# A change to a kernel

A Trainium2 kernel in raw Bass. Each change is traced through the code before it is run; then its result is given, and at the end why.

## The inputs

From the reference program:

~~~python
kernel_name = 'mk_conv_seq_d4_conv_nchw16_2bd185'
~~~

The reference program's inputs, by name, type and shape:

~~~text
x: float32 [8, 16, 512, 512]
L0_conv_w1: float32 [16, 16, 3, 3]
L0_conv_b1: float32 [16]
L0_conv_w2: float32 [16, 16, 3, 3]
L0_conv_b2: float32 [16]
L1_conv_W: float32 [16, 16, 3, 3]
L1_conv_b: float32 [16]
L2_conv_alpha_param: float32 []
L2_conv_beta_param: float32 []
L3_conv_weight: float32 [16, 16, 3, 3]
L3_conv_gamma: float32 [16]
L3_conv_beta: float32 [16]
~~~

## The kernel

This version passes the check below. Parts that the changes do not touch are left out, as marked.

~~~python
import numpy as np
import concourse.bass as bass
from concourse import mybir
from contextlib import ExitStack, contextmanager
F32 = mybir.dt.float32
F32R = mybir.dt.float32r
I32 = mybir.dt.int32
ACT = mybir.ActivationFunctionType
ALU = mybir.AluOpType
AX = mybir.AxisListType
SIDE = 512
P = 128
STEPS = 10
IMAGES = 4
STACK = IMAGES * SIDE
VALID = P - 4
BLOCKS = -(-(STACK - 4) // VALID)
ITEMS = (BLOCKS + 1) // 2
INNER = SIDE - 2
# ... lines 20 to 32 left out
def surface_constants():
# ... lines 34 to 39 left out
    for t, block in enumerate(sets):
        for p in range(P):
            row = VALID * block + p
            if (p < 2 and block > 0) or p >= P - 2 or row >= STACK:
                continue
            inner = min(max(row % SIDE, 1), SIDE - 2)
            for m, kernel in enumerate(kernels):
                half = len(kernel) // 2
                for tap in range(-half, half + 1):
                    if 0 <= inner + tap < SIDE:
                        source = row - row % SIDE + inner + tap - VALID * block
                        mats[source, t, m, p] = kernel[tap + half]
    masks = np.zeros((P, 4), np.float32)
    masks[2:P - 2, 0], masks[2:P - 2, 1] = 0.7, 0.3
    masks[0:P - 2, 2], masks[0:P - 2, 3] = 0.7, 0.3
# ... lines 55 to 66 stand in the diff
        masks = sb("masks", [P, 4])
        coef = sb("coef", [P, 6])
        cst = sb("cst", [P, 4])
        u = sb("u", [P, BLOCKS, SIDE])
        xst = sb("xst", [P, 4, SIDE])
        ost = sb("ost", [P, 4, SIDE])
        hi = sb("hi", [P, 5, SIDE + 2], F32R)
        lo = sb("lo", [P, 5, SIDE + 2], F32R)
        T = {}
        for name in ("px", "ga", "gb", "rs", "cs", "g", "w", "rt", "x1", "x2", "x3", "kd", "hd"):
            T[name] = sb("t_" + name, [P, 2 if clip or name in SINGLE else 5 if name in OWN_LAST else 4, INNER])
# ... lines 78 to 81 left out
        psum = ctx.enter_context(nc.psum_tensor(tag + "psum", [P, 8, 512], F32))
# ... lines 83 to 87 left out
        S = {n: sem(n) for n in names}
        seam = [sem(f"seam{k}") for k in range(ITEMS)]
        edge = {b // 2: sem(f"edge{b}") for b in EDGE_BLOCKS}
        x_in = [sem("x_in_even"), sem("x_in_odd")]
        stored = [sem(f"stored{i}") for i in range(4)]
# ... lines 93 to 95 left out
        def place(size, k):
            first = 4 if size == 5 and k == ITEMS - 1 else 2 * (k % 2) if size > 2 else 0
# ... lines 98 to 108 left out
        def ps(q, k):
            at = banks(q, k)
# ... lines 111 to 123 left out
        block = ctx.enter_context(nc.Block())
# ... lines 125 to 127 left out
        def _(sp):
# ... lines 129 to 135 left out
            def load(g, k):
                for b in range(2 * k, 2 * k + nb(k)):
                    rows = min(P, STACK - VALID * b)
# ... lines 139 to 221 left out
        def _(act):
# ... lines 223 to 234 left out
            def step(n0, t, g, first, final):
                def ux_copy(k, n):
                    act.wait_ge(S["mm_ux"], n + 1)
                    act.wait_ge(S["w"], old("px", n, k, first))
                    nc.scalar.activation(tile("px", k), ps("ux", k), ACT.Copy).then_inc(S["px"], 1)
                def next_hi(k, n):
                    nxt = (k + 1) % ITEMS
                    split_hi(n + 1, t + (nxt == 0), nxt, first and nxt > 0)
                def uy_square(k, n):
                    act.wait_ge(S["qc" if clip else "mm_uy"], n + 1)
                    act.wait_ge(S["x1"], old("gb", n, k, first))
                    act.wait_ge(S["g"], old("gb", n, k, first))
                    nc.scalar.activation(tile("gb", k), tile("qc", k) if clip else ps("uy", k), ACT.Square).then_inc(S["gb"], 1)
                def ux_square(k, n):
                    act.wait_ge(S["px"], n + 1)
                    act.wait_ge(S["x2"], old("ga", n, k, first))
                    act.wait_ge(S["g"], old("ga", n, k, first))
                    nc.scalar.activation(tile("ga", k), tile("px", k), ACT.Square).then_inc(S["ga"], 1)
                def uxx_copy(k, n):
                    act.wait_ge(S["mm_uxx"], n + 1)
                    act.wait_ge(S["rt"], old("rs", n, k, first))
                    nc.scalar.activation(tile("rs", k), ps("uxx", k), ACT.Copy).then_inc(S["rs"], 1)
                def uxy_square(k, n):
                    act.wait_ge(S["sc" if clip else "mm_uxy"], n + 1)
                    act.wait_ge(S["num1"], old("cs", n, k, first))
                    nc.scalar.activation(tile("cs", k), tile("sc", k) if clip else ps("uxy", k), ACT.Square).then_inc(S["cs"], 1)
                def gauss_square(k, n):
                    act.wait_ge(S["g"], n + 1)
                    act.wait_ge(S["k0"], old("kd", n, k, first))
                    nc.scalar.activation(tile("kd", k), tile("g", k), ACT.Square, bias=cst[:, 0:1]).then_inc(S["kd1"], 1)
                def gauss_log(k, n):
                    act.wait_ge(S["kd1"], n + 1)
                    nc.scalar.activation(tile("kd", k), tile("kd", k), ACT.Ln, bias=cst[:, 2:3]).then_inc(S["kd2"], 1)
                def gauss_exp(k, n):
                    act.wait_ge(S["kd2"], n + 1)
                    nc.scalar.activation(tile("kd", k), tile("kd", k), ACT.Exp, scale=-1.0).then_inc(S["rk"], 1)
                def mean_log(k, n):
                    act.wait_ge(S["g"], n + 1)
                    act.wait_ge(S["h0"], old("hd", n, k, first))
                    nc.scalar.activation(tile("hd", k), tile("g", k), ACT.Ln, bias=cst[:, 1:2]).then_inc(S["hd1"], 1)
                def mean_exp(k, n):
                    act.wait_ge(S["hd1"], n + 1)
                    nc.scalar.activation(tile("hd", k), tile("hd", k), ACT.Exp, scale=1.5, bias=cst[:, 3:4]).then_inc(S["hd2"], 1)
                def mean_log2(k, n):
                    act.wait_ge(S["hd2"], n + 1)
                    nc.scalar.activation(tile("hd", k), tile("hd", k), ACT.Ln, bias=cst[:, 2:3]).then_inc(S["hd3"], 1)
                def mean_exp2(k, n):
                    act.wait_ge(S["hd3"], n + 1)
                    nc.scalar.activation(tile("hd", k), tile("hd", k), ACT.Exp, scale=-1.0).then_inc(S["rh"], 1)
                def scaled_input(k, n):
                    for j in range(nb(k)):
                        m = 2 if 2 * k + j == 0 else 0
                        s = xst[:, 2 * (k % 2) + j, :]
                        act.wait_ge(x_in[k % 2], 16 * (g * slot_uses(k % 2 * 2) + g * slot_uses(k % 2 * 2 + 1) + k - k % 2 + nb(k)))
# ... lines 289 to 309 stand in the diff
            pe.wait_ge(S["mats_r"], n_sets)
            def free(q, k, n):
                if k == 0:
                    who = {"ux": [("ux", 1), ("uy", 1)], "uy": [("uyy", 1)], "uxx": [("uxy", 1)],
                           "uyy": [("uxx", 1), ("uyy", 1)], "uxy": [("ux", 0)]}[q]
                elif k == ITEMS - 1:
                    who = {"ux": [("uxy", 2)], "uy": [("uxy", 2)], "uxx": [("uxx", 1)], "uyy": [("uxx", 1)],
                           "uxy": [("uyy", 1)]}[q]
                elif k % 2 == 0:
# ... lines 319 to 328 left out
            with pe.Fori(0, groups * STEPS) as t:
                n0 = pe.snap(t * ITEMS)
                for k in range(ITEMS):
                    n = n0 + k
                    for q in ORDER:
# ... lines 334 to 337 left out
                        for j in range(nb(k)):
# ... lines 339 to 341 left out
                            for i, (part, shift, m) in enumerate(todo):
                                last = nc.tensor.matmul(psum[:, banks(q, k) + j, 0:INNER], mats[:, mset, m, :],
# ... lines 344 to 347 left out
        def _(pool):
            pool.wait_ge(S["coefs"], 4)
            def step(n0, t, g, first, final):
# ... lines 351 to 365 left out
        def _(dve):
# ... lines 367 to 393 left out
            def step(n0, t, g, first, final):
# ... lines 395 to 401 left out
                def next_lo(k, n):
                    nxt = (k + 1) % ITEMS
                    split_lo(n + 1, t + (nxt == 0), nxt)
                def term_uxx(k, n):
                    dve.wait_ge(S["rs"], n + 1)
                    dve.wait_ge(S["x"], old("x1", n, k, first))
                    V.scalar_tensor_tensor(out=tile("x1", k), in0=tile("gb", k), scalar=1.0, in1=tile("rs", k) if clip else ps("uxx", k),
                                           op0=ALU.add, op1=ALU.mult).then_inc(S["x1"], 1)
                def terms_uyy(k, n):
# ... lines 411 to 418 left out
                def term_uxy(k, n):
# ... lines 420 to 425 left out
                def mean_sum(k, n):
                    dve.wait_ge(S["x12"], n + 1)
                    dve.wait_ge(S["x3"], n + 1)
                    V.tensor_tensor(out=tile("x3", k), in0=tile("x3", k), in1=tile("x1", k), op=ALU.add).then_inc(S["x"], 1)
                def gauss(k, n):
                    dve.wait_ge(S["num1"], n + 1)
                    dve.wait_ge(S["rk"], n + 1)
                    V.tensor_tensor(out=tile("rt", k), in0=tile("rt", k), in1=tile("kd", k), op=ALU.mult).then_inc(S["k0"], 1)
                def gauss_clip(k, n):
                    dve.wait_ge(S["k0"], n + 1)
                    V.tensor_scalar(tile("rt", k), tile("rt", k), 5.0, -5.0, ALU.min, ALU.max).then_inc(S["k1"], 1)
                def mean(k, n):
                    dve.wait_ge(S["x"], n + 1)
                    dve.wait_ge(S["rh"], n + 1)
                    V.scalar_tensor_tensor(out=tile("x3", k), in0=tile("x3", k), scalar=coef[:, 3:4], in1=tile("hd", k),
                                           op0=ALU.mult, op1=ALU.mult).then_inc(S["h0"], 1)
                def mean_clip(k, n):
                    dve.wait_ge(S["h0"], n + 1)
                    V.tensor_scalar(tile("x3", k), tile("x3", k), coef[:, 4:5], coef[:, 5:6], ALU.min, ALU.max).then_inc(S["h1"], 1)
                def both(k, n):
                    dve.wait_ge(S["h1"], n + 1)
                    dve.wait_ge(S["k1"], n + 1)
                    V.scalar_tensor_tensor(out=tile("x3", k), in0=tile("rt", k), scalar=coef[:, 2:3], in1=tile("x3", k),
                                           op0=ALU.mult, op1=ALU.add).then_inc(S["d"], 1)
                def both_clip(k, n):
                    dve.wait_ge(S["d"], n + 1)
                    V.tensor_scalar(tile("x3", k), tile("x3", k), 1.0, -1.0, ALU.min, ALU.max).then_inc(S["d1"], 1)
                def update(k, n):
# ... lines 454 to 459 left out
                def side_columns(k, n):
                    dve.wait_ge(S["un"], n + 1)
                    rows = u[:, 2 * k:2 * k + nb(k), :]
                    V.tensor_copy(rows[:, :, 0:SIDE:SIDE - 1], rows[:, :, 1:SIDE - 1:SIDE - 3]).then_inc(S["u"], 1)
                def output(k, n):
                    for j in range(nb(k)):
# ... lines 466 to 468 left out
                        done = g * BLOCKS + b
                        dve.wait_ge(S["u"], n + 1)
                        dve.wait_ge(S["x3s"], done + 1)
                        dve.wait_ge(stored[slot], 16 * (g * slot_uses(slot) + k // 2))
                        V.scalar_tensor_tensor(out=o, in0=u[:, b, :], scalar=masks[:, m:m + 1], in1=xst[:, slot, :],
                                               op0=ALU.mult, op1=ALU.add).then_inc(S["out"], 1)
                        dve.wait_ge(S["out"], done + 1)
                        V.tensor_reduce(peak[:, bass.ds(g * BLOCKS + b, 1)], o, AX.X, ALU.max,
                                        apply_absolute_value=True).then_inc(S["peak"], 1)
                if clip:
                    for k in range(ITEMS):
                        n = n0 + k
                        clipped("px", "ux", n, k, ["w", "ga"])
                        clipped("qc", "uy", n, k, ["w", "gb"])
                        next_lo(k, n)
                        product_uxuy(k, n)
                        clipped("rs", "uxx", n, k, ["rt", "x1"])
                        dve.wait_ge(S["gb"], n + 1)
                        term_uxx(k, n)
# ... lines 488 to 519 stand in the diff
        self.semaphore = semaphore
        self.nc, self.name, self.src, self.dst, self.zeros, self.taps, self.batches = nc, name, src, dst, zeros, taps, batches
        self.bias, self.center, self.cst, self.peak, self.stats = bias, center, cst, peak, stats
        self.per_step, self.magic, self.gain, self.shift = per_step, magic, gain, shift
        with ExitStack() as self.ctx:
            self.xin = self.sb("xin", [P, 2, 2, UNIT, SIDE + 2], self.in_dt)
# ... lines 526 to 538 stand in the diff
    def sem(self, name):
        return self.semaphore(f"{self.name}_{name}")
    def sems(self, name):
# ... lines 542 to 622 stand in the diff
        self.out = self.sb("out", [P, 2, UNIT, SIDE])
        self.bank_read = self.done
# ... lines 625 to 689 stand in the diff
        self.bank_read, self.measured = self.done, self.sems("measured")
# ... lines 691 to 697 stand in the diff
    def vector(self, dve):
        self.pads(self.xin)
        def body(i, h):
            dve.wait_ge(self.done[h], i + 1)
            self.nc.vector.tensor_reduce(self.peak[:, bass.ds(2 * i + h, 1)], self.out[:, h], AX.XY, ALU.max,
# ... lines 703 to 708 stand in the diff
        self.scaled, self.rounded = self.sems("scaled"), self.sems("rounded")
        self.input_read, self.operand_ready, self.ready_each = self.scaled, self.rounded, 1
        if self.dst is not None:
            self.out = self.sb("out", [P, 2, UNIT, SIDE])
# ... lines 713 to 750 stand in the diff
    made = []
    def sem(name):
        made.append(nc.alloc_semaphore(name))
        return made[-1]
    yield sem
    nc.clear_and_free_semaphores(made)
    nc.all_engine_barrier()
def surface_either_way(nc, bound, u_in, u_out, mats, masks, alpha, beta, peak, groups):
    far = nc.values_load(bound[0:1, 0:1], min_val=0, max_val=1)
    with nc.If(far):
        with phase(nc) as sem:
            surface_phase(nc, sem, u_in, u_out, mats, masks, alpha, beta, peak, groups, True)
    with nc.Else():
        with phase(nc) as sem:
            surface_phase(nc, sem, u_in, u_out, mats, masks, alpha, beta, peak, groups, False)
def network(nc, x, w1, w2, w_posit, w_quant, vectors, alpha, beta, zeros, zeros16, average, mats, masks, out,
            batches=BATCH):
    shape = [BATCH, CH, SIDE, SIDE]
# ... lines 769 to 772 left out
    groups = batches * CH // IMAGES
    flat = lambda t: t.rearrange("b c r w -> (b c r) w")
    TAPS_SHAPE = [P, 2, 3, P]
    with ExitStack() as ctx:
        sb = lambda name, shp, dt=F32: ctx.enter_context(nc.sbuf_tensor(name, shp, dt))
        vec = sb("vec", [P, 5])
        cst = sb("cst", [P, 4])
        rates = sb("rates", [P, 2])
        avg = sb("avg", [P, P])
        scale = sb("scale", [P, 16])
# ... lines 783 to 795 stand in the diff
            taps_p = hb("taps_p", TAPS_SHAPE, BF16)
            tmp = [hb(f"tmp{i}", TAPS_SHAPE) for i in range(4)]
            with phase(nc) as sem:
                cleared, w_loaded, chain, reduced, w_peak = (sem(f"weights_{n}") for n in ("cleared", "loaded", "chain", "reduced", "peak"))
                with nc.Block() as block:
# ... lines 801 to 808 stand in the diff
                        sp.dma_start(avg[:], average).then_inc(w_loaded, 16)
                    @block.gpsimd
                    def _(pool):
                        pool.wait_ge(w_peak, 1)
                        nc.gpsimd.partition_all_reduce(scale[:, 1:2], scale[:, 0:1], P, bass.bass_isa.ReduceOp.max).then_inc(reduced, 1)
                    @block.vector
                    def _(dve):
                        V = nc.vector
                        for tile in (taps1, taps2, tapsp, tapsf):
                            V.memset(tile[:], 0.0).then_inc(cleared, 1)
                        for i, v in enumerate((-63.5 * 2 ** 23, MAGIC, 1e-5, 0.0)):
                            last = V.memset(cst[:, i:i + 1], v)
                        last.then_inc(cleared, 1)
                        dve.wait_ge(w_loaded, n_weights)
                        z, ki, po, sc = tmp
# ... lines 824 to 826 left out
                        V.tensor_scalar(ki[:].bitcast(I32), z[:].bitcast(I32), 24, None, ALU.logical_shift_right).then_inc(chain, 1)
                        dve.wait_ge(chain, 5)
                        V.tensor_scalar(po[:].bitcast(I32), po[:], 146.0 * 2 ** 23, 150.5 * 2 ** 23, ALU.add, ALU.min).then_inc(chain, 1)
                        V.tensor_scalar(sc[:].bitcast(I32), z[:].bitcast(I32), 0x7F800000, None, ALU.bitwise_and).then_inc(chain, 1)
                        dve.wait_ge(chain, 7)
                        V.scalar_tensor_tensor(out=sc[:], in0=po[:], scalar=-1.0, in1=sc[:], op0=ALU.add, op1=ALU.mult).then_inc(chain, 1)
                        dve.wait_ge(chain, 8)
                        V.tensor_tensor(out=z[:], in0=z[:], in1=sc[:], op=ALU.add).then_inc(chain, 1)
                        dve.wait_ge(chain, 9)
                        V.tensor_tensor(out=z[:], in0=z[:], in1=sc[:], op=ALU.subtract).then_inc(chain, 1)
                        dve.wait_ge(chain, 10)
                        V.scalar_tensor_tensor(out=taps_p[:], in0=z[:], scalar=0.5, in1=tapsp[:], op0=ALU.mult, op1=ALU.mult).then_inc(chain, 1)
                        V.tensor_reduce(scale[:, 0:1], tapsf[:, 0], AX.XY, ALU.max, apply_absolute_value=True).then_inc(w_peak, 1)
                        dve.wait_ge(reduced, 1)
                        V.tensor_scalar(scale[:, 2:3], scale[:, 1:2], 1.0 / 127.0, None, ALU.mult).then_inc(chain, 1)
# ... lines 842 to 848 left out
                    def _(act):
                        z, ki, po, sc = tmp
# ... lines 851 to 858 left out
                ReluConv(nc, sem, "relu", x, hidden, zeros, taps1, batches, bias=vec[:, 0:1])
# ... lines 860 to 862 left out
                BiasConv(nc, sem, "bias", posits, surface, zeros16, taps_p, batches, bias=vec[:, 2:3], peak=peak)
        with phase(nc) as sem:
            u_peak, u_all, u_bound = (sem(f"bound_{n}") for n in ("peak", "all", "done"))
            with nc.Block() as block:
                @block.gpsimd
                def _(pool):
# ... lines 869 to 871 left out
                def _(dve):
# ... lines 873 to 885 left out
        with phase(nc) as sem:
            v_peak, v_all, chain = (sem(f"step_{n}") for n in ("peak", "all", "chain"))
            with nc.Block() as block:
                @block.gpsimd
                def _(pool):
# ... lines 891 to 901 left out
        with ExitStack() as tail:
            tb = lambda name, shp, dt=F32: tail.enter_context(nc.sbuf_tensor(name, shp, dt))
# ... lines 904 to 908 left out
            with phase(nc) as sem:
                chain, averaged, root = (sem(f"mean_{n}") for n in ("chain", "averaged", "root"))
                with nc.psum_tensor("mean_ps", [P, 2], F32) as mean_ps, nc.Block() as block:
# ... lines 912 to 945 left out
                QuantConv(nc, sem, "last", smoothed, out, zeros, taps_q, batches, per_step=scale[:, 7:8], magic=cst[:, 1:2],
                          gain=fin[:, 10:11], shift=fin[:, 11:12])
# ... lines 948 to 972 left out
~~~

## The check

Each version is built for the chip and then run in the instruction-level simulator with its race detector on. The run must end, and the outputs must be finite and agree with the reference within bounds. A version can fail by a data race, a semaphore race, a deadlock, NaN or inf, wrong values, a read of memory that it has not written, or a refusal by the build. The simulator fills memory that was never written with NaN and refuses most reads of bytes that still belong to an earlier tile.

## Change 1, to the kernel above

~~~diff
--- before.py
+++ after.py
@@ -55,12 +55,10 @@
     return mats.reshape(P, -1), masks
 def surface_phase(nc, semaphore, u_in, u_out, mats_in, masks_in, alpha_in, beta_in, peak, groups, clip):
     ctx = ExitStack()
-    sb = lambda name, shape, dt=F32: ctx.enter_context(nc.sbuf_tensor(f"{name}{int(clip)}", shape, dt))
-    tag = f"c{int(clip)}_"
-    made = {}
+    sb = lambda name, shape, dt=F32: ctx.enter_context(nc.sbuf_tensor(f"flow_{name}_{int(clip)}", shape, dt))
+    tag = "bounded_" if clip else "free_"
     def sem(name):
-        made[name] = semaphore(tag + name)
-        return made[name]
+        return semaphore(tag + name)
     with ctx:
         n_sets = 1 + len(EDGE_BLOCKS)
         mats = sb("mats", [P, n_sets, N_MAT, P], F32R)
@@ -289,21 +287,50 @@
                         nc.scalar.activation(s, s, ACT.Copy, scale=masks[:, m + 1:m + 2]).then_inc(S["x3s"], 1)
                 if clip:
                     for k in range(ITEMS):
-                        for part in (next_hi, uy_square, ux_square, uxy_square,
-                                     gauss_square, gauss_log, gauss_exp, mean_log, mean_exp, mean_log2, mean_exp2):
-                            part(k, n0 + k)
+                        item = (k, n0 + k)
+                        next_hi(*item)
+                        uy_square(*item)
+                        ux_square(*item)
+                        uxy_square(*item)
+                        gauss_square(*item)
+                        gauss_log(*item)
+                        gauss_exp(*item)
+                        mean_log(*item)
+                        mean_exp(*item)
+                        mean_log2(*item)
+                        mean_exp2(*item)
                         if final:
-                            scaled_input(k, n0 + k)
+                            scaled_input(*item)
                     return
                 for k in range(ITEMS + final):
-                    now = (k, n0 + k) if k < ITEMS else None
                     before = ((k - 1) % ITEMS, n0 + k - 1) if k or not first else None
-                    for part, item in ((gauss_square, before), (ux_copy, now), (mean_log, before), (next_hi, now),
-                                       (gauss_log, before), (uy_square, now), (mean_exp, before), (ux_square, now),
-                                       (gauss_exp, before), (uxx_copy, now), (mean_log2, before), (mean_exp2, before),
-                                       (scaled_input, before if final and k else None), (uxy_square, now)):
-                        if item:
-                            part(*item)
+                    if before:
+                        gauss_square(*before)
+                    if k < ITEMS:
+                        ux_copy(k, n0 + k)
+                    if before:
+                        mean_log(*before)
+                    if k < ITEMS:
+                        next_hi(k, n0 + k)
+                    if before:
+                        gauss_log(*before)
+                    if k < ITEMS:
+                        uy_square(k, n0 + k)
+                    if before:
+                        mean_exp(*before)
+                    if k < ITEMS:
+                        ux_square(k, n0 + k)
+                    if before:
+                        gauss_exp(*before)
+                    if k < ITEMS:
+                        uxx_copy(k, n0 + k)
+                    if before:
+                        mean_log2(*before)
+                        mean_exp2(*before)
+                    if final and k:
+                        scaled_input(*before)
+                    if k < ITEMS:
+                        uxy_square(k, n0 + k)
             steps_of(act, step)
         @block.tensor
         def _(pe):
@@ -488,32 +515,57 @@
                         clipped("tc", "uyy", n, k, ["rt", "x2"])
                         terms_uyy(k, n)
                         clipped("sc", "uxy", n, k, ["cs", "x3"])
-                        for part in (term_uxy, mean_sum, gauss, mean, gauss_clip, mean_clip, both, both_clip, update, side_columns):
-                            part(k, n)
+                        term_uxy(k, n)
+                        mean_sum(k, n)
+                        gauss(k, n)
+                        mean(k, n)
+                        gauss_clip(k, n)
+                        mean_clip(k, n)
+                        both(k, n)
+                        both_clip(k, n)
+                        update(k, n)
+                        side_columns(k, n)
                         if final:
                             output(k, n)
                     return
                 for k in range(ITEMS + final):
-                    now = (k, n0 + k) if k < ITEMS else None
                     before = ((k - 1) % ITEMS, n0 + k - 1) if k or not first else None
-                    for part, item in ((next_lo, now), (product_uxuy, now), (term_uxx, now), (terms_uyy, now),
-                                       (gauss, before), (mean, before), (gauss_clip, before), (mean_clip, before),
-                                       (term_uxy, now), (both, before), (mean_sum, now), (update, before),
-                                       (side_columns, before), (output, before if final and k else None)):
-                        if item:
-                            part(*item)
+                    if k < ITEMS:
+                        next_lo(k, n0 + k)
+                        product_uxuy(k, n0 + k)
+                        term_uxx(k, n0 + k)
+                        terms_uyy(k, n0 + k)
+                    if before:
+                        gauss(*before)
+                        mean(*before)
+                        gauss_clip(*before)
+                        mean_clip(*before)
+                    if k < ITEMS:
+                        term_uxy(k, n0 + k)
+                    if before:
+                        both(*before)
+                    if k < ITEMS:
+                        mean_sum(k, n0 + k)
+                    if before:
+                        update(*before)
+                        side_columns(*before)
+                    if final and k:
+                        output(*before)
             steps_of(dve, step)
 BF16 = mybir.dt.bfloat16
 BATCH, CH = 8, 16
 ROWS = P // CH
-UNIT = 2
-UNITS = SIDE // (ROWS * UNIT)
+UNIT = 4
+STEP = ROWS * UNIT
+UNITS = SIDE // STEP
 PAIRS = UNITS // 2
 EDGE = 2 * CH
+SHIFTS = (1, 0, 2)
 MAGIC = 1.5 * 2.0 ** 23
 class Conv:
     in_dt = F32
-    extra_loads = 0
+    spread = True
+    stores = 16 * UNIT
     sync_stores = True
     def __init__(self, nc, semaphore, name, src, dst, zeros, taps, batches=BATCH,
                  bias=None, center=None, cst=None, peak=None, stats=None, per_step=None, magic=None, gain=None, shift=None):
@@ -526,13 +578,18 @@
             self.psum = self.ctx.enter_context(nc.psum_tensor(f"{name}_psum", [P, 2, UNIT, SIDE], F32))
             self.padded, self.loaded, self.products = self.sem("padded"), self.sems("loaded"), self.sems("products")
             self.bank_read, self.done, self.stored = self.sems("bank_read"), self.sems("done"), self.sems("stored")
-            self.operand, self.operand_ready, self.ready_each = self.xin, self.loaded, 16 * UNIT * (3 + self.extra_loads)
+            self.loads = 16 * (UNIT + 3)
+            self.operand, self.operand_ready, self.ready_each = self.xin, self.loaded, self.loads
+            if self.spread:
+                self.spreads = self.sems("spreads")
+                self.operand_ready, self.ready_each = self.spreads, len(SHIFTS) - 1
             self.input_read = self.products
             self.make()
             self.block = self.ctx.enter_context(nc.Block())
             self.block.sync(self.sync)
             self.block.tensor(self.tensor)
             self.block.scalar(self.scalar)
+            self.block.gpsimd(self.gpsimd)
             self.block.vector(self.vector)
     def sb(self, name, shape, dt=F32):
         return self.ctx.enter_context(self.nc.sbuf_tensor(f"{self.name}_{name}", shape, dt))
@@ -542,81 +599,120 @@
         return [self.sem(name + "0"), self.sem(name + "1")]
     def make(self):
         pass
-    def rows_of(self, t, b, first, n):
-        return t[bass.ds(b, 1), :, bass.ds(first, n), :].rearrange("a c r w -> (a r) c w")
-    def load_more(self, sp, b, r0, h, j):
+    def tile_rows(self, t, b, row):
+        return t[bass.ds(b, 1), :, bass.ds(row, ROWS), :].rearrange("a c r w -> (a r) c w")
+    def edge_rows(self, b, row, n):
+        return self.src[bass.ds(b, 1), :, bass.ds(row, n, ROWS), :].rearrange("a c j w -> (a c) j w")
+    def load_more(self, sp, i, b, row, h):
         pass
     def sync(self, sp):
-        xin, src, loaded = self.xin, self.src, self.loaded
+        xin, loaded = self.xin, self.loaded
         sp.wait_ge(self.padded, 2)
-        step = ROWS * UNIT
         def unit(i, b, row, h, first=False, last=False):
             sp.wait_ge(self.input_read[h], i)
-            self.wait_more(sp, i, h)
             for j in range(UNIT):
-                r0 = row + ROWS * j
-                sp.dma_start(xin[:, h, 0, j, 1:SIDE + 1], self.rows_of(src, b, r0, ROWS)).then_inc(loaded[h], 16)
-                top = self.zeros if first and j == 0 else self.rows_of(src, b, r0 - 1, 1)
-                sp.dma_start(xin[0:CH, h, 1, j, 1:SIDE + 1], top).then_inc(loaded[h], 16)
-                low = self.zeros if last and j == UNIT - 1 else self.rows_of(src, b, r0 + ROWS, 1)
-                sp.dma_start(xin[CH:EDGE, h, 1, j, 1:SIDE + 1], low).then_inc(loaded[h], 16)
-                self.load_more(sp, b, r0, h, j)
+                sp.dma_start(xin[:, h, 0, j, 1:SIDE + 1], self.tile_rows(self.src, b, row + ROWS * j)).then_inc(loaded[h], 16)
+            for j, n in ((0, 1), (1, UNIT - 1)) if h == 0 else ((0, UNIT),):
+                rows = self.zeros if first and j == 0 else self.edge_rows(b, row - 1 + ROWS * j, n)
+                sp.dma_start(xin[0:CH, h, 1, j:j + n, 1:SIDE + 1], rows).then_inc(loaded[h], 16)
+            for j, n in ((0, UNIT - 1), (UNIT - 1, 1)) if h == 1 else ((0, UNIT),):
+                rows = self.zeros if last and j > 0 else self.edge_rows(b, row + ROWS * (j + 1), n)
+                sp.dma_start(xin[CH:EDGE, h, 1, j:j + n, 1:SIDE + 1], rows).then_inc(loaded[h], 16)
         def output(i, b, row, h):
             if self.dst is not None and self.sync_stores:
                 self.store(sp, i, b, row, h)
-        with sp.Fori(0, self.batches) as b:
+        def image(b, first_image):
             i0 = sp.snap(b * PAIRS)
-            for h in range(2):
-                unit(i0, b, h * step, h, first=(h == 0))
+            unit(i0, b, 0, 0, first=True)
+            if not first_image:
+                self.load_more(sp, i0 - 1, b - 1, SIDE - STEP, 1)
+                output(i0 - 1, b - 1, SIDE - 2 * STEP, 0)
+            unit(i0, b, STEP, 1)
+            self.load_more(sp, i0, b, 0, 0)
+            if not first_image:
+                output(i0 - 1, b - 1, SIDE - STEP, 1)
             with sp.Fori(1, PAIRS - 1) as i:
-                row = sp.snap(2 * step * i)
-                for h in range(2):
-                    output(i0 + i - 1, b, row + (h - 2) * step, h)
-                    unit(i0 + i, b, row + h * step, h)
-            row = SIDE - 2 * step
-            for h in range(2):
-                output(i0 + PAIRS - 2, b, row + (h - 2) * step, h)
-                unit(i0 + PAIRS - 1, b, row + h * step, h, last=(h == 1))
-            for h in range(2):
-                output(i0 + PAIRS - 1, b, row + h * step, h)
+                row = sp.snap(2 * STEP * i)
+                unit(i0 + i, b, row, 0)
+                self.load_more(sp, i0 + i - 1, b, row - STEP, 1)
+                output(i0 + i - 1, b, row - 2 * STEP, 0)
+                unit(i0 + i, b, row + STEP, 1)
+                self.load_more(sp, i0 + i, b, row, 0)
+                output(i0 + i - 1, b, row - STEP, 1)
+            i, row = i0 + (PAIRS - 1), SIDE - 2 * STEP
+            unit(i, b, row, 0)
+            self.load_more(sp, i - 1, b, row - STEP, 1)
+            output(i - 1, b, row - 2 * STEP, 0)
+            unit(i, b, row + STEP, 1, last=True)
+            self.load_more(sp, i, b, row, 0)
+            output(i - 1, b, row - STEP, 1)
+        image(0, True)
+        if self.batches > 1:
+            with sp.Fori(1, self.batches) as b:
+                image(b, False)
+        b, i = self.batches - 1, self.batches * PAIRS - 1
+        self.load_more(sp, i, b, SIDE - STEP, 1)
+        for h in range(2):
+            output(i, b, SIDE - (2 - h) * STEP, h)
         if self.dst is not None:
             for h in range(2):
-                sp.wait_ge(self.stored[h], 16 * UNIT * self.batches * PAIRS)
-    def wait_more(self, sp, i, h):
-        pass
+                sp.wait_ge(self.stored[h], self.stores * self.batches * PAIRS)
     def store(self, eng, i, b, row, h):
         eng.wait_ge(self.done[h], i + 1)
         for j in range(UNIT):
-            eng.dma_start(self.rows_of(self.dst, b, row + ROWS * j, ROWS), self.out[:, h, j, :]).then_inc(self.stored[h], 16)
+            eng.dma_start(self.tile_rows(self.dst, b, row + ROWS * j), self.out[:, h, j]).then_inc(self.stored[h], 16)
     def units_and_stores(self, act, body):
         with act.Fori(0, self.batches) as b:
             with act.Fori(0, PAIRS) as pair:
                 i = act.snap(b * PAIRS + pair)
                 for h in range(2):
                     body(i, h)
-                    self.store(act, i, b, act.snap((2 * pair + h) * (ROWS * UNIT)), h)
+                    self.store(act, i, b, act.snap((2 * pair + h) * STEP), h)
     def units(self, eng, body):
         with eng.Fori(0, self.batches * PAIRS) as i:
             for h in range(2):
                 body(i, h)
+    def units_staggered(self, eng, body):
+        n = self.batches * PAIRS
+        body((0, 0), None)
+        with eng.Fori(0, n - 1) as i:
+            body((i, 1), (i, 0))
+            body((i + 1, 0), (i, 1))
+        body((n - 1, 1), (n - 1, 0))
+        body(None, (n - 1, 1))
     def tensor(self, pe):
+        mm = self.nc.tensor.matmul
         def body(i, h):
             pe.wait_ge(self.operand_ready[h], self.ready_each * (i + 1))
             pe.wait_ge(self.bank_read[h], i)
             for j in range(UNIT):
-                for s, k in ((0, P), (1, EDGE)):
+                for kw in range(3):
+                    mm(self.psum[:, h, j, :], self.taps[:, 0, kw, :], self.operand[:, h, 0, j, kw:kw + SIDE],
+                       start=(kw == 0), stop=False)
+                if self.spread:
+                    n = EDGE * len(SHIFTS)
+                    last = mm(self.psum[:, h, j, :], self.taps[0:n, 1, 0, :], self.operand[0:n, h, 1, j, 1:SIDE + 1],
+                              start=False, stop=True)
+                else:
                     for kw in range(3):
-                        last = self.nc.tensor.matmul(self.psum[:, h, j, :], self.taps[0:k, s, kw, :],
-                                                     self.operand[0:k, h, s, j, kw:kw + SIDE],
-                                                     start=(s == 0 and kw == 0), stop=(s == 1 and kw == 2))
+                        last = mm(self.psum[:, h, j, :], self.taps[:, 1, kw, :],
+                                  self.operand[:, h, 1, j, kw:kw + SIDE], start=False, stop=(kw == 2))
             last.then_inc(self.products[h], 1)
         self.units(pe, body)
     def pads(self, tile):
         self.nc.vector.memset(tile[:, :, 1, :, :], 0.0).then_inc(self.padded, 1)
         self.nc.vector.memset(tile[:, :, 0, :, 0:SIDE + 2:SIDE + 1], 0.0).then_inc(self.padded, 1)
+    def spread_edges(self, eng, copy, i, h):
+        eng.wait_ge(self.loaded[h], self.loads * (i + 1))
+        for place, kw in enumerate(SHIFTS):
+            if place:
+                copy(self.xin[EDGE * place:EDGE * (place + 1), h, 1, :, 1:SIDE + 1],
+                     self.xin[0:EDGE, h, 1, :, kw:kw + SIDE]).then_inc(self.spreads[h], 1)
     def vector(self, dve):
         self.pads(self.xin)
     def scalar(self, act):
+        pass
+    def gpsimd(self, pool):
         pass
 class ReluConv(Conv):
     def make(self):
@@ -625,65 +721,125 @@
     def scalar(self, act):
         def body(i, h):
             act.wait_ge(self.products[h], i + 1)
-            act.wait_ge(self.stored[h], 16 * UNIT * i)
+            act.wait_ge(self.stored[h], self.stores * i)
             self.nc.scalar.activation(self.out[:, h], self.psum[:, h], ACT.Relu, bias=self.bias).then_inc(self.done[h], 1)
         self.units(act, body)
+    def vector(self, dve):
+        self.pads(self.xin)
+        self.units(dve, lambda i, h: self.spread_edges(dve, self.nc.vector.tensor_copy, i, h))
 class PositConv(Conv):
-    extra_loads = 1
     sync_stores = False
     def make(self):
         sb = self.sb
         self.x = sb("x", [P, 2, UNIT, SIDE])
-        self.z, self.sign, self.ki, self.po, self.sc = (sb(n, [P, 2, UNIT, SIDE]) for n in ("z", "sign", "ki", "po", "sc"))
+        self.z, self.po, self.sc = (sb(n, [P, 2, UNIT, SIDE]) for n in ("z", "po", "sc"))
+        self.sign = sb("sign", [P, 2, UNIT, SIDE], BF16)
         self.out = sb("out", [P, 2, UNIT, SIDE], BF16)
         self.steps = {n: self.sems(n) for n in ("y", "sg", "z", "zc", "k", "ak", "po", "sc", "mg", "r1", "r2")}
         self.bank_read = self.steps["y"]
-    def load_more(self, sp, b, r0, h, j):
-        sp.dma_start(self.x[:, h, j, :], self.rows_of(self.center, b, r0, ROWS)).then_inc(self.loaded[h], 16)
-    def wait_more(self, sp, i, h):
+        self.x_loaded = self.sems("x_loaded")
+    def load_more(self, sp, i, b, row, h):
         sp.wait_ge(self.steps["z"][h], i)
         sp.wait_ge(self.steps["sg"][h], i)
+        for j in range(UNIT):
+            sp.dma_start(self.x[:, h, j], self.tile_rows(self.center, b, row + ROWS * j)).then_inc(self.x_loaded[h], 16)
     def scalar(self, act):
         A = self.nc.scalar.activation
         S = self.steps
-        def body(i, h):
+        def signs(i, h):
             y = self.x[:, h]
             act.wait_ge(S["y"][h], i + 1)
             act.wait_ge(self.done[h], i)
             A(self.z[:, h], y, ACT.Abs, scale=2.0).then_inc(S["z"][h], 1)
             A(self.sign[:, h], y, ACT.Sign).then_inc(S["sg"][h], 1)
             act.wait_ge(S["k"][h], i + 1)
-            A(self.po[:, h], self.ki[:, h].bitcast(I32), ACT.Abs, scale=float(2 ** 23), bias=self.cst[:, 0:1]).then_inc(S["ak"][h], 1)
-        self.units_and_stores(act, body)
+            po = self.po[:, h]
+            A(po, po.bitcast(I32), ACT.Abs, scale=float(2 ** 23), bias=self.cst[:, 0:1]).then_inc(S["ak"][h], 1)
+        def spread(i, h):
+            self.spread_edges(act, lambda to, rows: A(to, rows, ACT.Copy), i, h)
+        def image(b, first, last):
+            i0 = b * PAIRS
+            def pair_of(i, row, more):
+                signs(i, 1)
+                if more:
+                    spread(i + 1, 1)
+                self.store(act, i, b, row, 0)
+            signs(i0, 0)
+            spread(i0 + 1, 0)
+            if not first:
+                self.store(act, i0 - 1, b - 1, SIDE - STEP, 1)
+            with act.Fori(0, PAIRS - 2) as pair:
+                i, row = i0 + pair, act.snap(pair * (2 * STEP))
+                pair_of(i, row, True)
+                signs(i + 1, 0)
+                spread(i + 2, 0)
+                self.store(act, i, b, row + STEP, 1)
+            i, row = i0 + (PAIRS - 2), SIDE - 4 * STEP
+            pair_of(i, row, True)
+            signs(i + 1, 0)
+            if not last:
+                spread(i + 2, 0)
+            self.store(act, i, b, row + STEP, 1)
+            i, row = i0 + (PAIRS - 1), SIDE - 2 * STEP
+            pair_of(i, row, not last)
+            if last:
+                self.store(act, i, b, row + STEP, 1)
+        spread(0, 0)
+        spread(0, 1)
+        if self.batches > 1:
+            image(0, True, False)
+        if self.batches > 2:
+            with act.Fori(1, self.batches - 1) as b:
+                image(b, False, False)
+        image(self.batches - 1, self.batches == 1, True)
     def vector(self, dve):
         V = self.nc.vector
         S = self.steps
         self.pads(self.xin)
-        def body(i, h):
-            z, ki, po, sc, y = self.z[:, h], self.ki[:, h], self.po[:, h], self.sc[:, h], self.x[:, h]
+        def total(i, h):
+            y = self.x[:, h]
             dve.wait_ge(self.products[h], i + 1)
+            dve.wait_ge(self.x_loaded[h], 16 * UNIT * (i + 1))
             V.scalar_tensor_tensor(out=y, in0=self.psum[:, h], scalar=self.bias, in1=y, op0=ALU.add, op1=ALU.add).then_inc(S["y"][h], 1)
+        def exponent(i, h):
+            z, po, sc = self.z[:, h], self.po[:, h], self.sc[:, h]
             dve.wait_ge(S["z"][h], i + 1)
             V.tensor_scalar(z, z, 2.0 ** -11, 2.0 ** 13, ALU.max, ALU.min).then_inc(S["zc"][h], 1)
             dve.wait_ge(S["zc"][h], i + 1)
-            V.tensor_scalar(ki.bitcast(I32), z.bitcast(I32), 24, None, ALU.logical_shift_right).then_inc(S["k"][h], 1)
+            dve.wait_ge(S["mg"][h], i)
+            V.tensor_scalar(po.bitcast(I32), z.bitcast(I32), 24, None, ALU.logical_shift_right).then_inc(S["k"][h], 1)
+            dve.wait_ge(S["r2"][h], i)
             V.tensor_scalar(sc.bitcast(I32), z.bitcast(I32), 0x7F800000, None, ALU.bitwise_and).then_inc(S["sc"][h], 1)
+        def constant(i, h):
+            z, po, sc = self.z[:, h], self.po[:, h], self.sc[:, h]
             dve.wait_ge(S["ak"][h], i + 1)
             V.tensor_scalar(po.bitcast(I32), po, 146.0 * 2 ** 23, 150.5 * 2 ** 23, ALU.add, ALU.min).then_inc(S["po"][h], 1)
             dve.wait_ge(S["po"][h], i + 1)
             dve.wait_ge(S["sc"][h], i + 1)
             V.scalar_tensor_tensor(out=sc, in0=po, scalar=-1.0, in1=sc, op0=ALU.add, op1=ALU.mult).then_inc(S["mg"][h], 1)
+        def rounded(i, h):
+            z, sc = self.z[:, h], self.sc[:, h]
             dve.wait_ge(S["mg"][h], i + 1)
             V.tensor_tensor(out=z, in0=z, in1=sc, op=ALU.add).then_inc(S["r1"][h], 1)
             dve.wait_ge(S["r1"][h], i + 1)
             V.tensor_tensor(out=z, in0=z, in1=sc, op=ALU.subtract).then_inc(S["r2"][h], 1)
             dve.wait_ge(S["r2"][h], i + 1)
             dve.wait_ge(S["sg"][h], i + 1)
-            dve.wait_ge(self.stored[h], 16 * UNIT * i)
+            dve.wait_ge(self.stored[h], self.stores * i)
             V.scalar_tensor_tensor(out=self.out[:, h], in0=z, scalar=0.5, in1=self.sign[:, h], op0=ALU.mult, op1=ALU.mult).then_inc(self.done[h], 1)
-        self.units(dve, body)
+        def body(now, before):
+            if now:
+                total(*now)
+            if before:
+                constant(*before)
+            if now:
+                exponent(*now)
+            if before:
+                rounded(*before)
+        self.units_staggered(dve, body)
 class BiasConv(Conv):
     in_dt = BF16
+    spread = False
     sync_stores = False
     def make(self):
         self.out = self.sb("out", [P, 2, UNIT, SIDE])
@@ -691,7 +847,7 @@
     def scalar(self, act):
         def body(i, h):
             act.wait_ge(self.products[h], i + 1)
-            act.wait_ge(self.stored[h], 16 * UNIT * i)
+            act.wait_ge(self.stored[h], self.stores * i)
             act.wait_ge(self.measured[h], i)
             self.nc.scalar.activation(self.out[:, h], self.psum[:, h], ACT.Identity, bias=self.bias).then_inc(self.done[h], 1)
         self.units_and_stores(act, body)
@@ -703,6 +859,7 @@
                                          apply_absolute_value=True).then_inc(self.measured[h], 1)
         self.units(dve, body)
 class QuantConv(Conv):
+    spread = False
     def make(self):
         self.t = self.sb("t", [P, 2, 2, UNIT, SIDE + 2])
         self.operand = self.sb("q", [P, 2, 2, UNIT, SIDE + 2], BF16)
@@ -713,38 +870,44 @@
             self.bank_read = self.sems("relu")
     def scalar(self, act):
         A = self.nc.scalar.activation
-        last = self.batches * PAIRS
         def scale(i, h):
-            act.wait_ge(self.loaded[h], self.loads_each * (i + 1))
+            act.wait_ge(self.loaded[h], self.loads * (i + 1))
             act.wait_ge(self.rounded[h], i)
             A(self.t[:, h], self.xin[:, h], ACT.Identity, scale=self.per_step, bias=self.magic).then_inc(self.scaled[h], 1)
-        def body(i, h):
-            scale(i, h)
-            if self.dst is not None:
-                act.wait_ge(self.products[h], i + 1)
-                act.wait_ge(self.stored[h], 16 * UNIT * i)
-                A(self.out[:, h], self.psum[:, h], ACT.Relu, scale=self.gain, bias=self.shift).then_inc(self.bank_read[h], 1)
-        self.units(act, body)
-    loads_each = 16 * UNIT * 3
+        def relu(i, h):
+            act.wait_ge(self.products[h], i + 1)
+            act.wait_ge(self.stored[h], self.stores * i)
+            A(self.out[:, h], self.psum[:, h], ACT.Relu, scale=self.gain, bias=self.shift).then_inc(self.bank_read[h], 1)
+        def body(now, before):
+            if now:
+                scale(*now)
+            if before and self.dst is not None:
+                relu(*before)
+        self.units_staggered(act, body)
     def vector(self, dve):
         V = self.nc.vector
         self.pads(self.xin)
-        def body(i, h):
+        def whole(i, h):
             dve.wait_ge(self.scaled[h], i + 1)
             dve.wait_ge(self.products[h], i)
             V.tensor_scalar(self.operand[:, h], self.t[:, h], MAGIC, None, ALU.subtract).then_inc(self.rounded[h], 1)
-            if self.dst is None:
-                dve.wait_ge(self.products[h], i + 1)
-                for j in range(UNIT):
-                    at = bass.ds(6 * (2 * UNIT * i + UNIT * h + j), 6)
-                    last = V.bn_stats(self.stats[:, at], self.psum[:, h, j, :])
-                last.then_inc(self.bank_read[h], 1)
-            else:
-                dve.wait_ge(self.bank_read[h], i + 1)
-                V.tensor_scalar(self.out[:, h], self.out[:, h], 6.0, None, ALU.min).then_inc(self.done[h], 1)
-        self.units(dve, body)
-CONVS = ("w1", "w2", "W", "weight")
-STEP_ROWS = ((0, "b1"), (1, "b2"), (2, "b"), (3, "gamma"), (4, "beta"))
+        def statistics(i, h):
+            dve.wait_ge(self.products[h], i + 1)
+            for j in range(UNIT):
+                at = bass.ds(6 * (2 * UNIT * i + UNIT * h + j), 6)
+                last = V.bn_stats(self.stats[:, at], self.psum[:, h, j, :])
+            last.then_inc(self.bank_read[h], 1)
+        def bound(i, h):
+            dve.wait_ge(self.bank_read[h], i + 1)
+            V.tensor_scalar(self.out[:, h], self.out[:, h], 6.0, None, ALU.min).then_inc(self.done[h], 1)
+        def body(now, before):
+            if now:
+                whole(*now)
+            if before and self.dst is None:
+                statistics(*before)
+            elif before:
+                bound(*before)
+        self.units_staggered(dve, body)
 LIMIT, RATES = 9.8, 0.199
 @contextmanager
 def phase(nc):
@@ -783,13 +946,20 @@
         far = sb("far", [P, 1], I32)
         peak = sb("peak", [P, BLOCKS * BATCH * CH // IMAGES])
         taps_q = sb("taps_q", TAPS_SHAPE, BF16)
-        def banded(sp, tile, w, done):
+        def banded(sp, tile, w, spread, done):
             for o in range(ROWS):
                 for r in range(max(o - 1, 0), min(o + 2, ROWS)):
                     sp.dma_start(tile[CH * r:CH * (r + 1), 0, :, CH * o:CH * (o + 1)], w[r - o + 1]).then_inc(done, 16)
-            sp.dma_start(tile[0:CH, 1, :, 0:CH], w[0]).then_inc(done, 16)
-            sp.dma_start(tile[CH:EDGE, 1, :, P - CH:P], w[2]).then_inc(done, 16)
-        n_weights = 4 * 16 * (3 * ROWS) + 4 * 16
+            if spread:
+                for place, kw in enumerate(SHIFTS):
+                    at = EDGE * place
+                    sp.dma_start(tile[at:at + CH, 1, 0, 0:CH], w[0][:, kw, :]).then_inc(done, 16)
+                    sp.dma_start(tile[at + CH:at + EDGE, 1, 0, P - CH:P], w[2][:, kw, :]).then_inc(done, 16)
+            else:
+                sp.dma_start(tile[0:CH, 1, :, 0:CH], w[0]).then_inc(done, 16)
+                sp.dma_start(tile[CH:EDGE, 1, :, P - CH:P], w[2]).then_inc(done, 16)
+        n_own, n_spread, n_plain = 3 * ROWS - 2, 2 * len(SHIFTS), 2
+        n_weights = 16 * (4 * n_own + 2 * n_spread + 2 * n_plain + 4)
         with ExitStack() as head:
             hb = lambda name, shp, dt=F32: head.enter_context(nc.sbuf_tensor(name, shp, dt))
             taps1, taps2, tapsp, tapsf = (hb(n, TAPS_SHAPE) for n in ("taps1", "taps2", "tapsp", "tapsf"))
@@ -801,8 +971,8 @@
                     @block.sync
                     def _(sp):
                         sp.wait_ge(cleared, 4)
-                        for tile, w in ((taps1, w1), (taps2, w2), (tapsp, w_posit), (tapsf, w_quant)):
-                            banded(sp, tile, w, w_loaded)
+                        for tile, w, spread in ((taps1, w1, True), (taps2, w2, True), (tapsp, w_posit, False), (tapsf, w_quant, False)):
+                            banded(sp, tile, w, spread, w_loaded)
                         sp.dma_start(vec[:], vectors).then_inc(w_loaded, 16)
                         for i, rate in enumerate((alpha, beta)):
                             sp.dma_start(rates[:, i:i + 1], rate.rearrange("(a b) -> a b", a=1).to_broadcast([P, 1])).then_inc(w_loaded, 16)
~~~

### Trace

1. Hunks in order.
 - Surface phase: tensor and semaphore names change, and the `made` dict goes. The ScalarE and VectorE part lists are unrolled.
 - Conv constants: `UNIT` 2→4, `STEP`=32, `UNITS`=16, `PAIRS`=8, `SHIFTS`.
 - Conv: `loads`, `spreads`, edge DMAs, SP order, stores, matmul shapes, `units_staggered`.
 - ReluConv: VectorE spreads edges.
 - PositConv: `ki` folds into `po`, `sign` becomes BF16, `x_loaded` is new, and both engines' orders are staggered.
 - BiasConv and QuantConv: counts, staggering. `CONVS` and `STEP_ROWS` are removed.
 - Weights: `banded` gains `spread`, and `n_weights` is recounted.

2. Surface unrolling. ScalarE old order: gauss_square, ux_copy, mean_log, next_hi, gauss_log, uy_square, mean_exp, ux_square, gauss_exp, uxx_copy, mean_log2, mean_exp2, scaled_input, uxy_square. The new lines give the same order. The VectorE list also matches, with `output` under `final and k`. At k=0 with `first`, `before` is None in both forms. Same instructions.

3. Load counts. For h=0, tops (0,1),(1,3) and lows (0,4): 4+2+1=7 DMAs. For h=1, tops (0,4) and lows (0,3),(3,1): also 7. `self.loads = 16 * (UNIT + 3)` = 112. Agreed on both halves.

4. Edge indices. Top of tile j is `row - 1 + ROWS*j`; the low row is `row + ROWS*(j+1)`. Last unit, row 480: (0,3) gives 488, 496, 504, and j=3 takes zeros. First unit: j=0 takes zeros, then 7, 15, 23. Middle, i=3, h=1, row 224: tops 223..247, lows 232, 240, 248, then 256. All lie inside 512. Does `zeros` fit a [16,1,512] destination? The old main load already joined an [8,16,512] source to a [128,512] destination, so equal element counts are accepted by that DMA call.

5. Spread arithmetic. `xin[32:64,..,1:513] = xin[0:32,..,0:512]` for kw=0 and `xin[64:96] = xin[0:32,..,2:514]` for kw=2; place 0 is kw=1. The taps put `w[0][:,kw,:]` and `w[2][:,kw,:]` at `EDGE*place` in slot [1,0]. One K=96 matmul over 1:513 therefore sums the three shifts. Columns 0 and 513 come from `pads`, and SP's `wait_ge(self.padded, 2)` precedes every load, so `loaded` carries the memset's order on. Input and output start at different quadrants but each copy has one tensor input, so the Trainium skill's VectorE page's hang condition (two SBUF inputs) cannot arise.

6. Can a spread for unit i+1 overwrite what PE reads for i? The spread waits `loaded[h]` ≥ 112(i+2); those loads wait `input_read` = `products[h]` ≥ i+1. Closed. PE waits only `spreads` ≥ 2(i+1), but the spreading engine had waited for all 112, which covers slot 0 too.

7. Unspread convs now use all 128 rows of slot 1. BiasConv: rows 32..127 of `xin` are zeroed by `pads`. QuantConv: `t` becomes magic there and `operand` zero, since both are written whole. `taps_p` is written over its whole tile from cleared `tapsp`. The `taps_q` write is left out; its tile is full shape, and the old matmul read just rows 0:32 of its slot 1. Nothing printed leaves those rows out, so this stays a small doubt.

8. Weights. Own blocks 3·8−2=22. `n_weights` = 16(88+12+4+4) = 1728; DMAs: two tiles of 28, two of 24, plus vec, two rates, avg: 108. Equal.

9. PSUM. [P,2,4,512] F32 is 16 KiB, all eight banks; each j has one 2 KiB bank. PE waits `bank_read[h]` ≥ i before rewriting half h. Relu, Bias and Quant read only behind `products[h]`. The last of four matmuls increments, and the Trainium skill says MATMULs complete in order. Closed.

10. SP order. Loop i=1: unit(1,0) row 64, load_more(0,1) row 32, output(0,0) row 0, unit(1,1) row 96, load_more(1,0) row 64, output(0,1) row 32. Tail: i=7, then across images i0−1 with rows 448 and 480 of b−1; the end stores those rows of the last image. Each unit is stored once: 64·64=4096, matching `self.stores * batches * PAIRS`.

11. Posit start, as a deadlock question. ScalarE: spread(0,0), spread(0,1), signs(0,0). VectorE total(0,0) needs `x_loaded[0]` 64, issued after unit(0,1), with no blocked wait. signs(0,0) waits `k`; exponent(0,0) follows in the same VectorE body. Then spread(1,0) needs unit(1,0), behind `products[0]`≥1, met. signs(0,1) needs load_more(0,1), issued after unit(1,0). constant(0,0) has `ak`, rounded(0,0) has `sg`, so store(0,0) proceeds. load_more(1,0) waits `z`,`sg`≥1, both met, which frees total(1,0). Middle trips repeat this.

12. Posit ends. Loop pairs 0..5 reach signs(6,0), spread(7,0); pair 6 gives signs(6,1), spread(7,1), signs(7,0), spread(8,0) unless last; pair 7 gives signs(7,1), spread(8,1) unless last. Image 1 starts signs(8,0), spread(9,0), then stores (7,1). No unit is skipped or doubled.

13. Posit buffers. `po` gets the shift after `mg`≥i, its last reader. `sc` waits `r2`≥i. `z` and `sign` are rewritten after `done`≥i. `x` is reloaded after `z` and `sg`. `out` waits `stored`≥64i. `sign` in BF16 holds exact ±1 and 0. The in-place int-to-float Abs is elementwise on equal 4-byte elements. All covered.

14. Quant staggering. relu(1,0) needs `stored[0]`≥64; SP output(0,0) needs bound(0,0), run in VectorE body((0,1),(0,0)). scale(1,1) needs unit(1,1), issued before output(0,1). No cycle. Statistics columns: 8i+4h+j reaches 511, as before. BiasConv `peak` columns now end at 127; the reader's lines are left out.

15. Space. Posit holds 32896+16384+49152+8192+8192 = 114816 bytes plus about 30 KiB, well under the limit.

16. `sp.snap(b * PAIRS)` now receives a plain 0 in `image(0, True)`. Whether that is accepted is not printed. The removed names `CONVS` and `STEP_ROWS` have no printed use.

17. Forecast. No fault was met in the printed lines. The riskiest new access is the spread write into partitions 32..95 of `xin`, closed by `eng.wait_ge(self.loaded[h], self.loads * (i + 1))` behind `products`. Remaining doubt is a build refusal over unseen names or `snap` of an integer.

Verdict before the run: it passes the check (chance of passing: 80 in 100).

### Result

The version passed the check.

## Why change 1 passed

A near version deadlocked:

~~~text
DeadlockException: Deadlock detected!
simulate(): machine quiescent with 6 timeline(s) still parked — deadlock:
  Core 0: ACT waits for DVE, DVE waits for ACT.
  The program has branches, so an instruction said to be still to come may never run.
  Core 0: ACT is stuck at I-13213 (FusedRegOps, just before kernel.py:653): posit_done1 (Sem108) is 7 and must be >= 8. DVE I-1645 (TensorScalarPtr, kernel.py:814) adds 1 on each pass of its loop, and DVE is stuck in that loop at I-1632; 1 more instruction would add to it.
[cut]
~~~

From that version to this one (the hunks that bear on the fault; 2 others are left out):

~~~diff
--- before.py
+++ after.py
@@ -748,5 +758,5 @@
         def spread(i, h):
             self.spread_edges(act, lambda to, rows: A(to, rows, ACT.Copy), i, h)
-        def image(b, last):
+        def image(b, first, last):
             i0 = b * PAIRS
             def pair_of(i, row, more):
@@ -757,4 +767,6 @@
             signs(i0, 0)
             spread(i0 + 1, 0)
+            if not first:
+                self.store(act, i0 - 1, b - 1, SIDE - STEP, 1)
             with act.Fori(0, PAIRS - 2) as pair:
                 i, row = i0 + pair, act.snap(pair * (2 * STEP))
@@ -771,11 +783,14 @@
             i, row = i0 + (PAIRS - 1), SIDE - 2 * STEP
             pair_of(i, row, not last)
-            self.store(act, i, b, row + STEP, 1)
+            if last:
+                self.store(act, i, b, row + STEP, 1)
         spread(0, 0)
         spread(0, 1)
         if self.batches > 1:
-            with act.Fori(0, self.batches - 1) as b:
-                image(b, False)
-        image(self.batches - 1, True)
+            image(0, True, False)
+        if self.batches > 2:
+            with act.Fori(1, self.batches - 1) as b:
+                image(b, False, False)
+        image(self.batches - 1, self.batches == 1, True)
     def vector(self, dve):
         V = self.nc.vector
~~~

The riskiest place is the border between two images in PositConv. VectorE's `body` runs `total(now)`, `constant(before)`, `exponent(now)`, `rounded(before)`, so `rounded(7,1)`, which brings `done[1]` to 8, stands behind `exponent(8,0)`. That part opens with `dve.wait_ge(S["z"][h], i + 1)`, `z[0]` ≥ 9, which ScalarE's `signs(8,0)` supplies.

In this version the `pair_of` call for pair 7 is followed by the store of (7,1) only under `if last:`. The next image runs `signs(i0, 0)` and `spread(i0 + 1, 0)` before `self.store(act, i0 - 1, b - 1, SIDE - STEP, 1)`, so `z[0]` reaches 9 before ScalarE waits for `done[1]` ≥ 8.

The near version issued that store at the end of each image, ahead of `signs(8,0)`. Its message fits: ACT is stuck because "posit_done1 (Sem108) is 7 and must be >= 8", and DVE, inside the loop that owes the increment, waits for ACT. The printed part names no semaphore at I-1632; `z[0]` in `exponent(8,0)` is likely.

The rule comes from the code: a store in one engine's order may not precede the work that the staggered engine needs before finishing that unit. At the very end `body(None, (n - 1, 1))` needs no later unit. A chip run is not run.

The trace in hindsight. The forecast was right, but the deciding wait was not followed. Step 12 states the right order, "Image 1 starts signs(8,0), spread(9,0), then stores (7,1)", yet uses it only to count units. Step 11 proves the start and extends it with "Middle trips repeat this", without walking VectorE's `body((8,0),(7,1))`. Step 17 names the spread write as riskiest instead.

Step 9 is false in "The last of four matmuls increments": `last.then_inc` follows the j loop, so it is the last of 16 with `spread` and of 24 without.

The pass settles for the simulator the doubts on `taps_q` rows and the `peak` reader (steps 7 and 14), both resting on left-out lines, and on `snap` of 0 (step 16). Step 15 shows no sum for "about 30 KiB", but the printed tensors outside the phase come to 30,448 bytes per partition, so it holds for those.

To carry over. When a change staggers one engine's loop by a unit, walk the image borders with real semaphore values: on another engine that also supplies the next unit's work that the staggered body requires first, each store of the unit before must come after that work.
